# A change to a kernel

A Trainium2 kernel in Tile. Each change is traced through the code before it is run; then its result is given, and at the end why.

## The inputs

From the reference program:

~~~python
kernel_name = 'mk_flamingo_gated_d2_seqx_r4_57d6a2'
~~~

The reference program's inputs, by name, type and shape:

~~~text
x: float32 [8, 512, 512]
ctx_2048: float32 [8, 64, 512]
mask_BxS2_bk0: bool [8, 64]
g_xattn: float32 [2]
g_ffn: float32 [2]
L0_xattn_Wq: float32 [512, 512]
L0_xattn_Wg: float32 [512, 512]
L0_xattn_bg: float32 [512]
L0_xattn_Wkv: float32 [1024, 512]
L0_xattn_Wo: float32 [512, 512]
L0_ffn_proj1: float32 [2048, 512]
L0_ffn_proj1_bias: float32 [2048]
L0_ffn_proj2: float32 [512, 2048]
L0_ffn_proj2_bias: float32 [512]
L0_ffn_gate_w: float32 [512, 8]
L1_ffn_gate_weight: float32 [32, 512]
L1_ffn_gate_up_proj: float32 [32, 384, 512]
L1_ffn_down_proj: float32 [32, 512, 192]
L1_ffn_merge_groups: int32 [32]
L1_ffn_dominant_experts: int32 [8]
~~~

## The kernel

This version passes the check below. Parts that the changes do not touch are left out, as marked.

~~~python
import math
from contextlib import ExitStack
from types import SimpleNamespace
import concourse.bass as bass
import concourse.tile as tile
from concourse import mybir
from concourse._compat import with_exitstack
from concourse.bass import ds, ts
from concourse.masks import make_identity
F32 = mybir.dt.float32
I32 = mybir.dt.int32
U8 = mybir.dt.uint8
# ... lines 13 to 16 left out
PSUM = bass.MemoryType.PSUM
P = 128
B, S, D = 8, 512, 512
M = 64
NT = S // P
NC = D // P
HD = 32
DFF = 2048
NF = DFF // P
E, G, I = 32, 8, 192
NJ = G * I // P
# ... lines 28 to 30 left out
H2 = 256
class Ordered:
    def __init__(self, tc, name, on):
        self._tc, self._engine, self._name, self._on = tc, getattr(tc.nc, name), name, on
# ... lines 35 to 68 left out
):
    in_order = {"tensor", "vector", "scalar", "gpsimd", "sync"}
    nc = SimpleNamespace(**{e: Ordered(tc, e, in_order) for e in in_order})
    stack = ctx.enter_context
    const = stack(tc.tile_pool(name="const", bufs=1))
    work = stack(tc.tile_pool(name="work", bufs=2))
    small = stack(tc.tile_pool(name="small", bufs=2))
    dram = stack(tc.tile_pool(name="dram", bufs=1, space=bass.MemoryType.DRAM))
    phase = ExitStack()
    awork = phase.enter_context(tc.tile_pool(name="attention", bufs=1))
    first = ExitStack()
    start = first.enter_context(tc.tile_pool(name="start", bufs=1))
    ps = phase.enter_context(tc.tile_pool(name="ps", bufs=4, space=PSUM))
    kvp = first.enter_context(tc.tile_pool(name="kvp", bufs=2, space=PSUM))
    bank = {"ps": ps}
    def psum(name):
        return bank["ps"].tile([P, 512], F32, tag="ps", name=name)
    idle_banks = []
    def acc_bank(name):
        if not idle_banks:
            return bank["acc"].tile([P, 2, H2], F32, tag="acc", name=name), None
        n = idle_banks.pop(0)
        return bank["acc"].tile([P, 2, H2], F32, tag=f"acc{n}", name=name, bufs=1), n
    def temp(name):
        return work.tile([P, 512], F32, tag="t2", name=name, bufs=8)
# ... lines 94 to 97 left out
        return work.tile([P, 2, H2], F32, tag="ring", name=name, bufs=RING)
    xs = {}
    between = {
        (ph, b): dram.tile([P, NT, D], F32, tag=f"x_{ph}_{b}", name=f"x_{ph}_{b}")
        for ph in ("ff0", "ff1")
        for b in range(B)
    }
    def load_x(ph, b):
        if ph == "xa0" and b % 4 == 3:
            t = awork.tile([P, NT, D], F32, tag="x4", name=f"x_{ph}{b}")
        else:
            t = work.tile([P, NT, D], F32, tag="x", name=f"x_{ph}{b}", bufs=3)
        if ph == "xa0":
            src = x[ts(b, S), :].rearrange("(t p) d -> p t d", p=P)
        else:
            src = between[ph, b]
        queue = nc.scalar if ph == "xa0" and b > 1 else nc.sync
        queue.dma_start(out=t, in_=src)
        xs[ph, b] = t
    stores = []
    def flush():
        while stores:
            store_x(*stores.pop(0))
    def store_x(ph, b):
        t = xs.pop((ph, b))
        if ph == "ff1":
            for i in range(NT):
                nc.sync.dma_start(out=out[ds(b * S + i * P, P), :], in_=t[:, i, :])
        else:
            nc.scalar.dma_start(out=between[{"xa0": "ff0", "ff0": "ff1"}[ph], b], in_=t)
# ... lines 128 to 131 left out
    def load_kv(what, at):
        for c in range(NC):
            t = ring(f"w_{what}{c}").rearrange("p n f -> p (n f)")
            nc.sync.dma_start(out=t, in_=wkv[ts(c, P), at : at + D])
# ... lines 136 to 146 left out
    for _ in range(6):
# ... lines 148 to 167 left out
    GATE = {"xa0": gate_xa0, "ff0": gate_ff0, "ff1": gate_ff1}
    def work_out_gates():
        nc.vector.tensor_scalar(bg_half, bg_sb, 0.5, None, ALU.mult)
        nc.scalar.activation(gates, gates_in, AF.Tanh)
        nc.vector.tensor_scalar(gates_half, gates, 0.5, None, ALU.mult)
    def combining(eng, w):
        sub = ALU.subtract
        eng.tensor_tensor(w[5], w[3], w[1], sub)
        yield
        eng.tensor_tensor(w[1], w[1], w[0], sub)
        yield
        eng.tensor_tensor(w[4], w[3], w[1], sub)
        yield
        eng.tensor_tensor(w[6], w[2], w[4], sub)
        yield
    def combine(eng, w):
        for _ in combining(eng, w):
            pass
    def open_attention(name):
        t = awork.tile([P, 7, 2, H2], F32, tag=name, name=name)
        return [t[:, k] for k in range(7)]
    w_q, w_g, w_o = (open_attention(n) for n in ("w_q", "w_g", "w_o"))
    for half in range(2):
        for j in range(2):
            rows = wq.rearrange("(c p) f -> p c f", p=P)
            nc.sync.dma_start(out=w_q[2 * half + j], in_=rows[:, ts(half, 2), ts(j, H2)])
    raw_g = []
    for c in range(NC):
        raw_g.append(ring(f"raw_g{c}").rearrange("p n f -> p (n f)"))
        nc.sync.dma_start(out=raw_g[c], in_=wg[ts(c, P), :])
    rows = wo.rearrange("(c h e) f -> c h e f", c=NC, h=NC)
    for j in range(2):
        for h in range(NC):
            nc.sync.dma_start(out=w_o[2 * (h // 2) + j][:, h % 2, :], in_=rows[:, h, :, ts(j, H2)])
    load_x("xa0", 1)
    def order_gate():
        for c in range(NC):
            t = raw_g[c].rearrange("p (c h e) -> p h c e", c=NC, h=NC)
            for j in range(2):
                dst = w_g[2 * (c // 2) + j][:, c % 2, :].rearrange("p (h c e) -> p h c e", h=2, c=NC)
# ... lines 208 to 217 stand in the diff
        for i in range(n)
        for q in range(7)
    }
    picked = []
    def pick_experts():
        for g in range(G):
            picked.append(nc.sync.value_load(de_sb[0:1, g : g + 1], min_val=0, max_val=E - 1))
    def pieces(lo, hi, cut):
        at = lo
        while at < hi:
            end = min(hi, (at // I + 1) * I, (at // cut + 1) * cut)
            yield at // I, at, end
            at = end
    def raw_p1(t, i):
        src = p1.rearrange("(c p) f -> p c f", p=P)
        for half in range(2):
            for j in range(2):
                nc.sync.dma_start(
                    out=t[2 * half + j],
                    in_=src[:, ts(half, 2), DFF // 2 * j + H2 * i : DFF // 2 * j + H2 * (i + 1)],
                )
    def raw_p2(t, i):
        src = p2.rearrange("(c p) f -> p c f", p=P)
        for half in range(2):
            for j in range(2):
                c = NF // 2 * half + 2 * i
                nc.sync.dma_start(out=t[2 * half + j], in_=src[:, c : c + 2, ts(j, H2)])
    def raw_gu(t, i):
        for g, lo, hi in pieces(H2 * i, H2 * (i + 1), H2):
            for j in range(2):
                at = j * I + lo - g * I
                for half in range(2):
                    nc.sync.dma_start(
                        out=t[2 * half + j][:, :, lo - H2 * i : hi - H2 * i],
                        in_=gu[ds(picked[g], 1), ts(half, H2), at : at + hi - lo].rearrange(
# ... lines 253 to 255 left out
    def raw_dn(t, i):
        for g, lo, hi in pieces(512 * i, 512 * (i + 1), P):
            c = lo // P - 4 * i
            for j in range(2):
                nc.sync.dma_start(
                    out=t[2 * (c // 2) + j][lo % P : (hi - 1) % P + 1, c % 2, :],
                    in_=dn[ds(picked[g], 1), lo - g * I : hi - g * I, ts(j, H2)].rearrange(
                        "o i h -> (o i) h"
                    ),
                )
    def build_weights(ph, tile7):
        todo = {
            "ff0": (("up", raw_p1, 4), ("down", raw_p2, 4)),
            "ff1": (("up", raw_gu, 6),),
        }[ph]
        todo = [(kind, raw, i) for kind, raw, n in todo for i in range(n)]
        def load(kind, raw, i):
# ... lines 273 to 278 stand in the diff
            following = load(*todo[n + 1]) if n + 1 < len(todo) else None
            yield from combining(nc.gpsimd, t)
            for q in range(7):
# ... lines 282 to 309 stand in the diff
        mv = small.tile([P, NT, 2], F32, tag="mv", name=f"mv_{tag}")
        if ph == "xa0":
            in_order.add("vector")
        for t in range(NT):
            st = small.tile([P, 6], F32, tag="st", name=f"st_{tag}_{t}")
            nc.vector.bn_stats(st, xb[:, t, :])
            nc.vector.bn_aggr(mv[:, t, :], st)
        if b:
            in_order.discard("vector")
        var = small.tile([P, NT], F32, tag="var", name=f"var_{tag}")
        nc.vector.tensor_scalar(var, mv[:, :, 1], LN_EPS, None, ALU.add)
        rstd = small.tile([P, NT], F32, tag="rstd", name=f"rstd_{tag}")
        nc.gpsimd.tensor_tensor(rstd, var, neg_half, ALU.pow)
        if ph == "xa0" or tag.startswith("ff1") or tag == "ff0_0":
            yield
        if tag.startswith("ff1"):
            yield
        xn = {}
        def norm(t):
            xn[t] = work.tile([P, D], F32, tag="xn", name=f"xn_{tag}_{t}")
            nc.vector.tensor_scalar(
                xn[t], xb[:, t, :], mv[:, t, 0:1], rstd[:, t : t + 1], ALU.subtract, ALU.mult
            )
        def turn(t):
# ... lines 334 to 336 left out
            at = t % 2 * 2 + t // 2 if tag.startswith("ff1") else t
            nc.scalar.copy(xnT[:, :, ts(at, P)], pt)
# ... lines 339 to 353 left out
    turned = [dram.tile([P, NC, M], F32, tag=f"turned{b}", name=f"turned_{b}") for b in range(B)]
    shares = [dram.tile([G * NT, P], F32, tag=f"shares{b}", name=f"shares_{b}") for b in range(B)]
    blocks = {}
    kv = {}
    def keys_values():
        ctxT, k, v, banks = {}, {}, {}, {}
# ... lines 360 to 362 left out
        def transposed(pair):
# ... lines 364 to 366 left out
            ctxT[pair] = start.tile([P, NC, P], F32, tag="ctxT", name=f"ctxT_{pair}", bufs=4)
            nc.scalar.copy(ctxT[pair], pt)
        def projected(what, pair):
            p = banks[what, pair] = psum(f"p{what}_{pair}")
# ... lines 371 to 374 left out
        def taken(what, pair):
            p = banks.pop((what, pair))
            if what == "k":
                k[pair] = start.tile([P, D], F32, tag="k", name=f"k_{pair}", bufs=2)
                features(k[pair], p, f"k_{pair}")
            else:
                nc.scalar.copy(v[pair % 2][:, :, 0:P], p.rearrange("p (c q) -> p c q", q=P))
        def summed(pair):
            p = [kvp.tile([P, NC, H2], F32, tag="kv", name=f"pkv_{2 * pair + r}") for r in range(2)]
            banks["s", pair] = p
            for c in range(NC):
                for r in range(2):
                    rows = ts(r, M)
                    nc.tensor.matmul(
                        p[r][:, c, 0 : P + HD],
                        lhsT=k[pair][rows, ts(c, P)],
                        rhs=v[pair % 2][rows, c, :],
# ... lines 392 to 394 left out
        def kept(pair):
            for r, p in enumerate(banks.pop(("s", pair))):
                b = 2 * pair + r
                summary = awork.tile([P, NC, HD], F32, tag=f"summary{b}", name=f"summary_{b}")
                copy = nc.vector.tensor_copy if r else nc.scalar.copy
                for h in range(NC):
                    copy(summary[ts(h, HD)], p[ts(h, HD), :, ts(h, HD)])
                ksum = awork.tile([P, NC, HD], F32, tag=f"ksum{b}", name=f"ksum_{b}")
                nc.vector.tensor_tensor(
                    ksum, p[:, :, P : P + HD], heads.unsqueeze(1).to_broadcast([P, NC, HD]), ALU.mult
# ... lines 405 to 410 left out
    def features(dst, src, tag):
        shape = [P, *src.shape[1:]]
# ... lines 413 to 415 left out
        nc.scalar.activation(e, src, AF.Relu, scale=-1.0)
# ... lines 417 to 422 left out
    def token_combinations(ph, b, xnT):
        s = work.tile([P, 4, 2, H2], F32, tag="S", name=f"S_{ph}_{b}", bufs=1)
        a11, a12 = xnT[:, 0:2, 0:H2], xnT[:, 2:4, 0:H2]
        a21, a22 = xnT[:, 0:2, H2:S], xnT[:, 2:4, H2:S]
# ... lines 427 to 431 left out
    def prep_ff0(b):
        xnT = yield from normed("ff0", b, f"ff0_{b}")
        xb = xs["ff0", b]
# ... lines 435 to 438 left out
    def cross_attention(b):
        xb = xs["ff1", b]
        c2 = hpool.tile([P, D], F32, tag="ctx", name=f"ctxd_{b}", bufs=2)
# ... lines 442 to 452 left out
        ctxT = hpool.tile([P, NC, M], F32, tag="ctxdT", name=f"ctxdT_{b}", bufs=2)
# ... lines 454 to 550 left out
        for _ in range(4):
# ... lines 552 to 563 left out
    def spread_share(b, i):
        t = hpool.tile([P, 2, S], F32, tag="share", name=f"share_{b}_{i}", bufs=3)
        rows = shares[b].rearrange("(g t) q -> g (t q)", t=NT)
# ... lines 567 to 573 left out
    ORDER = (1, 2, 6, 5, 7, 4, 3)
    SLOT = {1: 0, 2: 2, 3: 3, 4: 6, 5: 1, 6: 4, 7: 5}
    BANK = {1: "x", 6: "x", 7: "x", 4: "x", 5: "w", 3: "w", 2: "z"}
    OPENS, CLOSES = (1, 5, 2), (4, 3, 2)
    class Unit:
        banks: dict
        order, head = ORDER, 5
# ... lines 581 to 592 left out
    class Up(Unit):
        kind = "up"
        def __init__(self, ph, b, i):
            self.ph, self.b, self.i, self.tag = ph, b, i, f"{ph}_{b}_{i}"
            self.banks, self.numbers, self.s = {}, {}, {}
# ... lines 598 to 617 left out
        def after(self, m, p):
# ... lines 619 to 624 left out
            if m == 6:
                held = "scalar" in in_order
                in_order.add("scalar")
                for _ in self.first:
                    pass
                if not held:
                    in_order.discard("scalar")
            if m == 7:
                self.rest(self.part(2, 2, self.banks["w"], self.s[7]))
            if m == 4:
                self.rest(self.part(2, 1, p, None))
            if m == 3:
                self.rest(self.part(1, 2, p, self.s[6]))
        def rest(self, part):
            for _ in part:
                pass
    inner = {}
    def combine_inner(at, prefix=""):
        a11, a12, a21, a22, s1, s2 = (inner[prefix + k][:, at, :] for k in INNER)
        nc.vector.tensor_tensor(s1, a21, a22, ALU.add)
        nc.vector.tensor_tensor(s2, s1, a11, ALU.subtract)
        nc.vector.tensor_tensor(a21, a11, a21, ALU.subtract)
    INNER = ("a11", "a12", "a21", "a22", "s1", "s2")
    def open_inner(ph, b, n):
        for k in INNER:
            inner[k] = hpool.tile([P, n, H2], F32, tag=k, name=f"{k}_{ph}_{b}")
    class Ff0Up(Up):
        def part(self, r, c, p, s):
            if (r, c) == (1, 1) and self.i == 0:
                open_inner("ff0", self.b, NF // 2)
            h = inner[f"a{r}{c}"][:, ts(self.i, 2), :]
            if s is not None:
                nc.vector.tensor_tensor(h, p, s, ALU.add)
                p = h
            yield
            for n in range(2):
                f = NF // 2 * (c - 1) + 2 * self.i + n
                nc.scalar.activation(h[:, n, :], p[:, n, :], AF.Gelu, bias=b1_sb[:, f : f + 1])
            if (r, c) == (1, 2):
                combine_inner(ts(self.i, 2))
    FF1_UNITS = (1, 0, 3, 2, 5, 4)
    class Ff1Up(Up):
        def part(self, r, c, p, s):
            if (r, c) == (1, 1):
                if self.i == FF1_UNITS[0]:
                    open_inner("ff1", self.b, NJ // 2)
                self.g = {}
            if c == 1:
                g = halves(temp(f"g{r}_{self.tag}"))
                th = halves(temp(f"th{r}_{self.tag}"))
                if s is not None:
                    nc.vector.tensor_tensor(g, p, s, ALU.add)
                    p = g
                yield
                nc.scalar.activation(th, p, AF.Tanh, scale=0.5)
                nc.vector.scalar_tensor_tensor(g, th, 1.0, p, ALU.add, ALU.mult)
                share = spread_of[self.b, self.i][:, :, ts(r - 1, H2)]
                nc.vector.tensor_tensor(g, g, share, ALU.mult)
                self.g[r] = g
                if r == 2:
                    h = inner["a2" + "12"[self.i % 2]][:, ts(self.i // 2, 2), :]
                    nc.vector.tensor_tensor(h, self.up22, g, ALU.mult)
            else:
                h = inner[f"a{r}" + "12"[self.i % 2]][:, ts(self.i // 2, 2), :]
                u = halves(temp(f"up{r}_{self.tag}"))
                nc.vector.tensor_tensor(u, p, s, ALU.add)
                if r == 2:
                    self.up22 = u
                else:
                    nc.vector.tensor_tensor(h, u, self.g[1], ALU.mult)
                    if self.i % 2 == 0:
                        combine_inner(ts(self.i // 2, 2))
    class Down(Unit):
        kind, i, prefix = "down", 0, ""
        def __init__(self, ph, b, chunks):
            self.ph, self.b, self.chunks, self.tag, self.banks = ph, b, chunks, f"{ph}_{b}_down", {}
            self.numbers = {}
        def product(self, m, p):
            names = {1: "a11", 2: "a12", 4: "a22", 5: "s1", 6: "s2", 7: "a21", 3: "s2"}
            if m == 1:
                self.inner = {k: inner[self.prefix + k] for k in INNER}
            a = self.inner[names[m]]
            w = self.weights(m)
            for k in range(self.chunks):
                for t in range(2):
                    nc.tensor.matmul(
                        p[:, t, :],
                        lhsT=a[:, k, ts(t, P)],
                        rhs=w[k // 2][:, k % 2, :],
                        **self.mark(m, 2 * k + t),
                    )
        def after(self, m, p):
            xb = xs[self.ph, self.b]
            parts = {1: (1, 1), 2: (1, 1), 6: (1, 2), 7: (2, 2), 4: (2, 1), 3: (1, 2)}
            todo = [(parts[m], p)] if m in parts else []
            if m == 7:
                todo.append(((2, 2), self.banks["w"]))
            for (r, c), src in todo:
                dst = xb[:, ts(r - 1, 2), ts(c - 1, H2)]
                nc.vector.scalar_tensor_tensor(dst, src, GATE[self.ph], dst, ALU.mult, ALU.add)
            if m == 6:
                s2, a12 = self.inner["s2"], self.inner["a12"]
                nc.vector.tensor_tensor(s2, a12, s2, ALU.subtract)
# ... lines 728 to 740 stand in the diff
            if m in self.OPENS:
                two = [acc_bank(f"{name}{k}_{self.tag}") for k in range(2)]
                self.banks[name] = [t.rearrange("p n (h q) -> p (n h) q", q=P) for t, _ in two]
                self.numbers[name] = [n for _, n in two]
            self.product(m, self.banks[name])
# ... lines 746 to 821 stand in the diff
            super().__init__("xa0", b, 0)
            self.tag = f"q{b}"
            self.q = aunits.tile([P, NC, S], F32, tag="q", name=f"q_{b}", bufs=2)
        def weights(self, m):
            return (w_q[SLOT[m]],)
        def part(self, r, c, p, s):
            t = halves(temp(f"qs{r}{c}_{self.tag}"))
            if s is not None:
                nc.vector.tensor_tensor(t, p, s, ALU.add)
            else:
                nc.scalar.copy(t, p)
            p = t
            yield
            features(self.q[:, ts(c - 1, 2), ts(r - 1, H2)], p, f"{r}{c}_{self.tag}")
    class GUp(Up):
        def __init__(self, b):
            super().__init__("xa0", b, 1)
            self.tag = f"g{b}"
            self.th = aunits.tile([P, NC, S], F32, tag="th", name=f"th_{b}")
        def weights(self, m):
            return (w_g[SLOT[m]],)
        def part(self, r, c, p, s):
            dst = self.th[:, ts(c - 1, 2), ts(r - 1, H2)]
            if s is not None:
                nc.vector.tensor_tensor(dst, p, s, ALU.add)
                p = dst
            yield
            for n in range(2):
                f = 2 * (c - 1) + n
                nc.scalar.activation(dst[:, n, :], p[:, n, :], AF.Tanh, bias=bg_half[:, f : f + 1], scale=0.5)
    over = {}
    def denominators(b, q):
        pd = psum(f"pd_{b}")
        for c in range(NC):
            nc.tensor.matmul(pd[ts(c, HD), :], lhsT=kv[b][1][:, c, :], rhs=q[:, c, :], start=True, stop=True)
            in_order.add("tensor")
        in_order.discard("tensor")
        z = temp(f"z_{b}")
        nc.vector.tensor_scalar(z, pd, ATT_EPS, None, ALU.add)
        yield
        for r in range(2):
            nc.vector.reciprocal(z[:, ts(r, H2)], z[:, ts(r, H2)])
            yield
        over[b] = dram.tile([P, S], F32, tag=f"over{b}", name=f"over_{b}")
        nc.sync.dma_start(out=over[b], in_=z)
        yield
    def spread(b):
        rows = over[b].rearrange("(c h k) t -> c k h t", c=NC, k=8)
        over[b] = aunits.tile([P, NC, S], F32, tag="over", name=f"spread_{b}")
        for c in range(NC):
            nc.sync.dma_start(out=over[b][ts(c, HD)], in_=rows[c, 0].partition_broadcast(HD))
    def gated(b, th, half):
        for h in (2 * half, 2 * half + 1):
            nc.vector.scalar_tensor_tensor(
                th[:, h, :], th[:, h, :], 1.0, over[b][:, h, :], ALU.add, ALU.mult
            )
    def numerators(b, q):
        summary = kv[b][0]
        pn = [psum(f"pn{h}_{b}") for h in range(NC)]
        in_order.add("tensor")
        for c in range(NC):
            for h in range(NC):
                rows = ts(h, HD)
                nc.tensor.matmul(
                    pn[h][ts(c, HD), :], lhsT=summary[rows, c, :], rhs=q[rows, c, :], start=True, stop=True
                )
        return pn
    def attended(b, th, pn):
        if b < B - 1:
            a = aunits.tile([P, 2, 2, 2, H2], F32, tag="a", name=f"a_{b}")
# ... lines 892 to 895 left out
        for h in range(NC):
            nc.vector.tensor_tensor(
                a[:, :, h // 2, h % 2, :], halves(th[:, h, :]), halves(pn[h]), ALU.mult
            )
        for k in ("s1", "s2"):
            inner["x" + k] = aunits.tile([P, 2, H2], F32, tag=k, name=f"{k}_xa0_{b}")
        for r in range(2):
            for c in range(2):
                inner[f"xa{r + 1}{c + 1}"] = a[:, r, c]
        combine_inner(slice(0, 2), "x")
    class ODown(Down):
        def __init__(self, b):
            super().__init__("xa0", b, 2)
            self.prefix = "x"
# ... lines 910 to 912 left out
    def steps(units, late=late):
        for u in units:
            for n, m in enumerate(u.order[: u.head]):
                yield u, m
                if n == 0:
                    yield from late
                    late.clear()
            late.extend((u, k) for k in u.order[u.head :])
    work_list = (
        [("xa0", b, prep_xa0(b)) for b in range(B)]
        + [("ff0", b, prep_ff0(b)) for b in range(B)]
        + [("ff1", b, prep_ff1(b)) for b in range(B)]
# ... lines 925 to 950 left out
    next(prep)
# ... lines 952 to 955 left out
    next(prep)
    kept(0)
    next(prep)
    next(prep)
# ... lines 960 to 963 left out
    combine(nc.vector, w_q)
# ... lines 965 to 972 left out
    next(prep)
    summed(3)
    kept(3)
    for _ in prep:
        pass
    set_aside()
    first.close()
    bank["acc"] = phase.enter_context(tc.tile_pool(name="acc", bufs=4, space=PSUM, reuse_waits="tile"))
    aunits = phase.enter_context(tc.tile_pool(name="attention_units", bufs=1, reuse_waits="tile"))
    in_order -= {"tensor", "vector", "scalar"}
    builder = build_weights("ff0", lambda name: [ring(f"raw_{name}_{q}") for q in range(7)])
    done = None
    ticks = iter(range(10**6))
    def tick():
        if next(ticks) % 3 == 2:
            next(builder, None)
    for b in range(B):
        prep = work_list[b + 1][2]
        if b == B // 2 + 1:
            nc.vector.tensor_scalar(b2_sb, b2_sb, gate_ff0, None, ALU.mult)
        q = QUp(b)
        for n, (u, m) in enumerate(steps([q])):
            u.step(m)
            if done and n in (1, 3):
                gated(done[0], done[2], n // 2)
            if b == B - 1 and n == 1:
                load_x("ff0", 0)
# ... lines 1000 to 1002 left out
        if done:
            attended(done[0], done[2], numerators(*done[0:2]))
        g = GUp(b)
        den = denominators(b, q.q)
        for n, (u, m) in enumerate(steps([g])):
# ... lines 1008 to 1010 left out
            if n == 1:
                if b + 2 < B:
                    load_x("xa0", b + 2)
                elif b + 1 == B:
                    load_x("ff0", 1)
            if b == B - 1 and n > 3:
                next(den, None)
            if n == 3 or n > 3 and not done:
                some(prep)
        if not done:
            for _ in den:
                pass
            spread(b)
        if b == B - 1:
            for _ in den:
                pass
            spread(b)
            pn = numerators(b, q.q)
        for n, (u, m) in enumerate(steps([ODown(done[0])] if done else [])):
            u.step(m)
            in_order.discard("tensor")
            if b < B - 1:
                next(den, None)
                if n == 6:
                    spread(b)
            elif n in (1, 2):
                gated(b, g.th, n - 1)
            elif n == 4:
                attended(b, g.th, pn)
            if n in ((0, 1, 3, 5) if b < B - 1 else (4, 5, 6)):
                some(prep)
            tick()
        for _ in prep:
            pass
        done = b, q.q, g.th
    for _ in builder:
# ... lines 1047 to 1054 stand in the diff
    for n in range(B, 3 * B):
        plan += [(u, m, n) for u, m in steps(units_of(*work_list[n][0:2]), later)]
    plan += [(u, m, 3 * B - 1) for u, m in later]
    ring_w = {}
# ... lines 1059 to 1070 stand in the diff
                continue
            key = (u.ph, u.kind, u.b, u.i, m)
            ring_w[key] = []
            for i in [u.i] if u.kind == "up" else range(u.chunks // 2):
                t = ring(f"w_{u.ph}_{u.kind}_{u.b}_{i}_{m}")
# ... lines 1076 to 1085 stand in the diff
    for _ in range(RING):
        next(loads)
    for u, m in [*steps([ODown(B - 1)]), *late]:
        u.step(m)
    late.clear()
    flush()
    phase.close()
    bank.update(
        ps=stack(tc.tile_pool(name="ff_ps", bufs=3, space=PSUM, reuse_waits="tile")),
        acc=stack(tc.tile_pool(name="ff_acc", bufs=1, space=PSUM, reuse_waits="tile")),
    )
    idle_banks += range(5)
    hpool = stack(tc.tile_pool(name="inner", bufs=1, reuse_waits="tile"))
    router_sb = hpool.tile([P, NC, E], F32, tag="router_w", name="router_sb")
    nc.gpsimd.dma_start(out=router_sb, in_=router.rearrange("(c p) e -> p c e", p=P))
    of_group = hpool.tile([P, G, E], F32, tag="of_group", name="of_group")
    mg_i = hpool.tile([P, E], I32, tag="mg_i", name="mg_i")
    nc.gpsimd.dma_start(out=mg_i, in_=mg.rearrange("e o -> o e").partition_broadcast(P))
    mg_f = hpool.tile([P, E], F32, tag="mg_f", name="mg_f")
    def groups():
        nc.vector.tensor_copy(mg_f, mg_i)
        for g in range(G):
# ... lines 1108 to 1124 stand in the diff
    for u, m, n in plan:
        if n != at:
            if n == 2 * B:
                in_order.clear()
            if at is not None and n < 3 * B:
                for _ in work_list[n][2]:
# ... lines 1131 to 1138 stand in the diff
        for _ in range(tiles_of(u, m)):
            next(loads, None)
# ... lines 1141 to 1159 stand in the diff
        if n == B + 2 and k == 10:
            groups()
        if k == 20 and n + 2 < 3 * B:
            load_x(*work_list[n + 2][0:2])
        prep = work_list[n + 1][2]
        if held:
            if u.kind == "down" and u.b == work_list[n][1] and m == u.order[ahead]:
                for _ in prep:
                    pass
            continue
        ahead = 1 if n < 2 * B else 3
        until = sum(p == n for _, _, p in plan) - 7 + ahead
        count = steps_of(*work_list[n + 1])
        if k * count // until > (k - 1) * count // until:
            held = next(prep, None) == "last"
    while pending:
        pending.pop(0)()
    flush()
def kernel(**inputs):
    import numpy as np
    import concourse.bacc as bacc
    from concourse.bass_utils import run_bass_kernel_spmd
    a = {k: np.asarray(v) for k, v in inputs.items()}
    laid_out = {
# ... lines 1184 to 1194 left out
        "b1": a["L0_ffn_proj1_bias"].reshape(NF, P).T,
# ... lines 1196 to 1205 left out
    for name, v in laid_out.items():
        v = np.ascontiguousarray(v)
        arrays[f"in_{name}"] = v
        args.append(
            nc.dram_tensor(f"in_{name}", v.shape, U8 if v.dtype == bool else mybir.dt.from_np(v.dtype), kind="ExternalInput").ap()
        )
    args.append(nc.dram_tensor("out", (B * S, D), F32, kind="ExternalOutput").ap())
# ... lines 1213 to 1216 left out
~~~

## The check

Each version is built for the chip and then run in the instruction-level simulator with its race detector on. The run must end, and the outputs must be finite and agree with the reference within bounds. A version can fail by a data race, a semaphore race, a deadlock, NaN or inf, wrong values, a read of memory that it has not written, or a refusal by the build. The simulator fills memory that was never written with NaN and refuses most reads of bytes that still belong to an earlier tile. Tile gives a tile its slot at its first write; tiles of one tag take their slots in the order in which the code first writes them, while other ready work may be reordered; a deadlock over slots is found when the kernel is built.

## Change 1, to the kernel above

~~~diff
--- before.py
+++ after.py
@@ -208,10 +208,16 @@
                 nc.scalar.copy(dst, t[:, ts(j, 2)])
         combine(nc.gpsimd, w_g)
         combine(nc.gpsimd, w_o)
-    SPLIT_ORDER = (2, 4, 1, 6, 5, 7, 3)
+    SPLIT_ORDER = {"ff0": (1, 4, 2, 6, 5, 7, 3), "ff1": (2, 4, 1, 6, 5, 7, 3)}
+    SPLIT_CHUNKS = {"ff0": NF // 4, "ff1": NJ // 4}
     SPLIT_INNER = (1, 2, 4, 5, 6, 7, 3)
-    SPLIT_CHUNKS = NJ // 4
-    stream = dram.tile([P, 7, 7, SPLIT_CHUNKS, P], F32, tag="stream", name="stream")
+    SPLIT_SLOT = {1: 0, 6: 1, 2: 2, 3: 3, 4: 4, 5: 5, 7: 6}
+    ONCE = 2
+    stream = {
+        ph: dram.tile([P, 7, 7, n, P], F32, tag=f"stream_{ph}", name=f"stream_{ph}")
+        for ph, n in SPLIT_CHUNKS.items()
+    }
+    streamed = set()
     store = {
         (ph, kind, i, q): dram.tile([P, 2, H2], F32, tag=f"{ph}_{kind}{i}_{q}", name=f"{ph}_{kind}{i}_{q}")
         for ph, kind, n in (("ff0", "up", 4), ("ff0", "down", 4), ("ff1", "up", 6))
@@ -273,6 +279,15 @@
             t = tile7(f"{ph}_{kind}{i}")
             raw(t, i)
             return t
+        if ph == "ff1":
+            for kind, raw, i in todo:
+                t = load(kind, raw, i)
+                yield
+                yield from in_twos(combining(nc.gpsimd, t))
+                for q in range(7):
+                    nc.sync.dma_start(out=store[ph, kind, i, q], in_=t[q])
+                yield
+            return
         t = load(*todo[0])
         yield
         for n, (kind, raw, i) in enumerate(todo):
@@ -282,28 +297,38 @@
                 nc.sync.dma_start(out=store[ph, kind, i, q], in_=t[q])
             yield
             t = following
-        if ph == "ff1":
-            yield from build_stream(tile7)
-    def build_stream(tile7):
-        place = [SPLIT_ORDER.index(m) for m in (1, 5, 2, 3, 6, 7, 4)]
-        for i in range(SPLIT_CHUNKS):
-            t = tile7(f"ff1_down{i}")
-            w = [t[k] for k in place]
-            raw_dn(w, i)
-            yield
-            yield from combining(nc.gpsimd, w)
-            t = buildp_view(t)
-            more = buildp_view(tile7(f"ff1_split{i}"))
-            m = {
-                1: t[:, :, 0, 0], 5: t[:, :, 0, 1], 2: t[:, :, 1, 0], 3: t[:, :, 1, 1],
-                6: more[:, :, 0, 0], 7: more[:, :, 0, 1], 4: more[:, :, 1, 0],
-            }
-            for dst, a, b in ((7, 3, 5), (5, 5, 1), (6, 3, 5), (4, 2, 6)):
-                nc.gpsimd.tensor_tensor(m[dst], m[a], m[b], ALU.subtract)
+    def in_twos(steps):
+        for n, _ in enumerate(steps):
+            if n % 2:
                 yield
-            for n, k in enumerate(SPLIT_INNER):
-                nc.sync.dma_start(out=stream[:, :, n, i, :], in_=m[k])
-            yield
+    def build_stream(ph, raw, tile7):
+        place = [SPLIT_ORDER[ph].index(m) for m in (1, 5, 2, 3, 6, 7, 4)]
+        for i in range(SPLIT_CHUNKS[ph]):
+            t = tile7(f"{ph}_down{i}")
+            w = [t[:, k] for k in place]
+            raw(w, i)
+            yield
+            yield from in_twos(combining(nc.gpsimd, w))
+            b = t.rearrange("p k n (h q) -> p k n h q", q=P)
+            b11, b12, b21, b22 = (b[:, :, n, h] for n in range(2) for h in range(2))
+            def keep(m, w):
+                nc.sync.dma_start(out=stream[ph][:, :, SPLIT_INNER.index(m), i, :], in_=w)
+            sub = ALU.subtract
+            for m, w in ((1, b11), (2, b21), (3, b22)):
+                keep(m, w)
+            yield
+            nc.gpsimd.tensor_tensor(b12, b12, b11, sub)
+            keep(5, b12)
+            yield
+            nc.gpsimd.tensor_tensor(b22, b22, b12, sub)
+            keep(6, b22)
+            yield
+            nc.gpsimd.tensor_tensor(b21, b21, b22, sub)
+            nc.gpsimd.tensor_tensor(b11, b22, b11, sub)
+            keep(4, b21)
+            keep(7, b11)
+            yield
+        streamed.add(ph)
     def normed(ph, b, tag):
         xb = xs[ph, b]
         xnT = work.tile([P, NC, S], F32, tag="xnT", name=f"xnT_{tag}")
@@ -728,13 +753,13 @@
             if m == 3:
                 stores.append((self.ph, self.b))
     class SplitDown(Unit):
-        kind, i = "down", 0
-        order, head = SPLIT_ORDER, 6
+        kind, i, head = "down", 0, 6
         BANK = {2: "z", 4: "v", 1: "x", 6: "x", 7: "x", 5: "w", 3: "w"}
         OPENS, CLOSES = (2, 4, 1, 5), (2, 4, 7, 3)
         NAMES = {1: "a11", 2: "a12", 4: "a22", 5: "s1", 6: "s2", 7: "a21", 3: "s2"}
-        def __init__(self, ph, b, chunks):
-            self.ph, self.b, self.chunks, self.tag, self.banks = ph, b, chunks, f"{ph}_{b}_down", {}
+        def __init__(self, ph, b):
+            self.ph, self.b, self.tag, self.banks = ph, b, f"{ph}_{b}_down", {}
+            self.chunks, self.order = SPLIT_CHUNKS[ph], SPLIT_ORDER[ph]
             self.combined, self.numbers = {}, {}
         def step(self, m):
             name = self.BANK[m]
@@ -746,76 +771,110 @@
             self.after(m, self.banks[name])
             if m in self.CLOSES:
                 idle_banks.extend(self.numbers[name])
+            n = self.order.index(m) + 1
+            if n < 7:
+                self.combine(self.order[n])
         def quarters(self, m):
             a = inner[self.NAMES[m]].rearrange("p (k n) (t q) -> p t n k q", n=2, q=P)
-            return {f"{t + 1}{n + 1}": a[:, t, n] for t in range(2) for n in range(2)}
+            return [a[:, t, n] for t in range(2) for n in range(2)]
         def combine(self, m):
-            a = self.quarters(m)
-            s = second.tile([P, 4, self.chunks, P], F32, tag="split", name=f"split{m}_{self.tag}", bufs=2)
-            nc.vector.tensor_tensor(s[:, 0], a["21"], a["22"], ALU.add)
-            nc.vector.tensor_tensor(s[:, 1], s[:, 0], a["11"], ALU.subtract)
-            nc.vector.tensor_tensor(s[:, 2], a["11"], a["21"], ALU.subtract)
-            nc.vector.tensor_tensor(s[:, 3], a["12"], s[:, 1], ALU.subtract)
+            a11, a12, a21, a22 = self.quarters(m)
+            s = [
+                splits.tile([P, self.chunks, P], F32, tag="split", name=f"split{m}{k}_{self.tag}", bufs=7)
+                for k in range(4)
+            ]
+            nc.vector.tensor_tensor(s[0], a21, a22, ALU.add)
+            nc.vector.tensor_tensor(s[1], s[0], a11, ALU.subtract)
+            nc.vector.tensor_tensor(s[2], a11, a21, ALU.subtract)
+            nc.vector.tensor_tensor(s[3], a12, s[1], ALU.subtract)
             self.combined[m] = s
         def product(self, m, p):
-            a, s = self.quarters(m), self.combined.pop(m)
+            (a11, a12, _, a22), s = self.quarters(m), self.combined.pop(m)
             w = ring_w[self.ph, self.kind, self.b]
-            operand = {1: a["11"], 2: a["12"], 4: a["22"], 5: s[:, 0], 6: s[:, 1], 7: s[:, 2], 3: s[:, 3]}
+            operand = {1: a11, 2: a12, 4: a22, 5: s[0], 6: s[1], 7: s[2], 3: s[3]}
+            opened = set() if m in self.OPENS else {0, 1}
             for n, k in enumerate(SPLIT_INNER):
                 for c in range(self.chunks):
-                    at = (SPLIT_ORDER.index(m) * 7 + n) * self.chunks + c
+                    at = (self.order.index(m) * 7 + n) * self.chunks + c
+                    bank, place = divmod(SPLIT_SLOT[k], 4)
                     nc.tensor.matmul(
-                        p[n // 4][:, n % 4, :],
+                        p[bank][:, place, :],
                         lhsT=operand[k][:, c, :],
                         rhs=w[at // 4][:, ts(at % 4, P)],
-                        start=m in self.OPENS and n % 4 == 0 and c == 0,
+                        start=bank not in opened,
                         stop=True,
                         skip_group_check=True,
                     )
+                    opened.add(bank)
+        def joined(self, m):
+            def onto(k, by):
+                return lambda: nc.vector.tensor_tensor(m(k), m(k), m(by), ALU.add)
+            rows = slice(SPLIT_SLOT[2], SPLIT_SLOT[3] + 1), slice(SPLIT_SLOT[4], SPLIT_SLOT[5] + 1)
+            first = m(slice(SPLIT_SLOT[1], SPLIT_SLOT[6] + 1))
+            ops = [onto(6, 1), onto(7, 6), onto(6, 5)]
+            ops.append(lambda: nc.vector.tensor_tensor(m(rows[0]), m(rows[0]), first, ALU.add))
+            return [*ops, onto(4, 7), onto(5, 7)], [m(r) for r in rows]
+        def gated(self, dst, src):
+            nc.vector.scalar_tensor_tensor(dst, src, GATE[self.ph], dst, ALU.mult, ALU.add)
+        def at_once(self, m, p, parts):
+            t = [temp(f"part{m}{k}_{self.tag}").rearrange("p (s q) -> p s q", q=P) for k in range(2)]
+            nc.scalar.copy(t[0], p[0])
+            nc.scalar.copy(t[1][:, 0:3], p[1][:, 0:3])
+            def places(k):
+                if isinstance(k, slice):
+                    return t[k.start // 4][:, k.start % 4 : k.start % 4 + 2].rearrange("p s q -> p (s q)")
+                return t[SPLIT_SLOT[k] // 4][:, SPLIT_SLOT[k] % 4]
+            ops, rows = self.joined(places)
+            for op in ops:
+                op()
+            xb = xs[self.ph, self.b]
+            for r, c in parts:
+                for n in range(2):
+                    self.gated(xb[:, 2 * (r - 1) + n, ts(c - 1, H2)], rows[n])
         def after(self, m, p):
-            if m == SPLIT_ORDER[0]:
-                t = second.tile([P, 7, 4, P], F32, tag="sums", name=f"sums_{self.tag}")
-                self.sums = {(r + 1, c + 1): t[:, :, 2 * r + c, :] for r in range(2) for c in range(2)}
-                self.all_sums = t
+            if m == 6:
+                nc.vector.tensor_tensor(inner["s2"], inner["a12"], inner["s2"], ALU.subtract)
+            if self.ph == "ff0":
+                parts = {1: [(1, 1)], 2: [(1, 1)], 4: [(2, 1)], 6: [(1, 2)], 3: [(1, 2)], 5: [(2, 2)]}
+                self.at_once(m, p, parts.get(m, [(2, 2), (2, 1)]))
+                if m == 3:
+                    stores.append((self.ph, self.b))
+                return
+            if m == self.order[0]:
+                self.sums = second.tile([P, 4, 7, P], F32, tag="sums", name=f"sums_{self.tag}")
             def first(part):
-                nc.scalar.copy(self.sums[part][:, 0:4], p[0])
-                nc.scalar.copy(self.sums[part][:, 4:7], p[1][:, 0:3])
+                nc.scalar.copy(self.sums[:, part, 0:4], p[0])
+                nc.scalar.copy(self.sums[:, part, 4:7], p[1][:, 0:3])
             def more(part):
                 for at, src in ((slice(0, 4), p[0]), (slice(4, 7), p[1][:, 0:3])):
-                    dst = self.sums[part][:, at]
+                    dst = self.sums[:, part, at]
                     nc.vector.tensor_tensor(dst, src, dst, ALU.add)
             if m in (2, 4, 6, 5):
-                first({2: (1, 1), 4: (2, 1), 6: (1, 2), 5: (2, 2)}[m])
+                first({2: 0, 4: 2, 6: 1, 5: 3}[m])
             if m == 7:
-                more((2, 2))
-                more((2, 1))
+                more(3)
+                more(2)
             if m in (1, 3):
-                more({1: (1, 1), 3: (1, 2)}[m])
-            if m == 6:
-                nc.vector.tensor_tensor(inner["s2"], inner["a12"], inner["s2"], ALU.subtract)
+                more({1: 0, 3: 1}[m])
             last = self.b == B - 1
             if m == 3:
-                pending.extend(self.whole(0, 1) if last else self.whole(None, None))
+                pending.extend(self.whole(ds(1, 1) if last else slice(0, 4)))
             if m == 1 and last:
-                pending.extend(self.whole(0, 0))
+                pending.extend(self.whole(ds(0, 1)))
             if m == 7 and last:
-                pending.extend(self.whole(1, None))
-        def whole(self, r, c):
-            x5 = xs[self.ph, self.b].rearrange("p (t r) (c h q) -> p t h (r c) q", t=2, c=2, q=P)
-            at = slice(0, 4) if r is None else ts(r, 2) if c is None else ds(2 * r + c, 1)
-            m = {k: self.all_sums[:, n, at] for n, k in enumerate(SPLIT_INNER)}
-            def onto(k, by):
-                return lambda: nc.vector.tensor_tensor(m[k], m[k], m[by], ALU.add)
-            def out_of(k, t, h):
-                dst = x5[:, t, h, at]
-                return lambda: nc.vector.scalar_tensor_tensor(dst, m[k], GATE[self.ph], dst, ALU.mult, ALU.add)
-            def done():
-                if (r, c) in ((None, None), (0, 1)):
-                    stores.append((self.ph, self.b))
-            return [
-                onto(6, 1), out_of(1, 0, 0), out_of(2, 0, 0), onto(5, 6), out_of(5, 0, 1), out_of(3, 0, 1),
-                out_of(5, 1, 1), out_of(7, 1, 1), onto(7, 6), out_of(7, 1, 0), out_of(4, 1, 0), done,
-            ]
+                pending.extend(self.whole(slice(2, 4)))
+        def whole(self, at):
+            def places(k):
+                if isinstance(k, slice):
+                    return self.sums[:, at, k].rearrange("p a s q -> p a (s q)")
+                return self.sums[:, at, SPLIT_SLOT[k]]
+            ops, rows = self.joined(places)
+            x4 = xs[self.ph, self.b].rearrange("p (t r) (c y) -> p t (r c) y", t=2, c=2)
+            for n in range(2):
+                ops.append(lambda n=n: self.gated(x4[:, n, at], rows[n]))
+            if at != ds(0, 1) and at != slice(2, 4):
+                ops.append(lambda: stores.append((self.ph, self.b)))
+            return ops
     class QUp(Up):
         ph, i = "xa0", 0
         def __init__(self, b):
@@ -1047,8 +1106,8 @@
         pass
     def units_of(ph, b):
         if ph == "ff0":
-            return [Ff0Up(ph, b, i) for i in range(4)] + [Down(ph, b, NF // 2)]
-        return [Ff1Up(ph, b, i) for i in FF1_UNITS] + [SplitDown(ph, b, NJ // 4)]
+            return [Ff0Up(ph, b, i) for i in range(4)] + [Down(ph, b, NF // 2) if b < ONCE else SplitDown(ph, b)]
+        return [Ff1Up(ph, b, i) for i in FF1_UNITS] + [SplitDown(ph, b)]
     pending = []
     later = []
     plan = []
@@ -1059,12 +1118,13 @@
     def load_steps():
         for u, m, _ in plan:
             if isinstance(u, SplitDown):
-                flat = stream.rearrange("p a b c q -> p (a b c q)")
+                assert u.ph in streamed
+                flat = stream[u.ph].rearrange("p a b c q -> p (a b c q)")
                 w = ring_w.setdefault((u.ph, u.kind, u.b), [])
-                while 4 * len(w) < (SPLIT_ORDER.index(m) + 1) * 7 * SPLIT_CHUNKS:
+                while 4 * len(w) < (u.order.index(m) + 1) * 7 * u.chunks:
                     at = 4 * P * len(w)
                     t = ring(f"w_{u.ph}_{u.kind}_{u.b}_{len(w)}").rearrange("p n f -> p (n f)")
-                    n = min(4 * P, 49 * SPLIT_CHUNKS * P - at)
+                    n = min(4 * P, 49 * u.chunks * P - at)
                     nc.sync.dma_start(out=t[:, 0:n], in_=flat[:, at : at + n])
                     w.append(t)
                     yield
@@ -1076,10 +1136,10 @@
                 nc.sync.dma_start(out=t, in_=store[u.ph, u.kind, i, SLOT[m]])
                 ring_w[key].append(t)
                 yield
-    down_of = {u.b: u for u, _, _ in plan if isinstance(u, SplitDown)}
+    down_of = {(u.ph, u.b): u for u, _, _ in plan if isinstance(u, SplitDown)}
     def tiles_of(u, m):
         if isinstance(u, SplitDown):
-            n, of = SPLIT_ORDER.index(m), 7 * SPLIT_CHUNKS
+            n, of = u.order.index(m), 7 * u.chunks
             return -(-of * 7 // 4) - of * 6 // 4 if n == 6 else of * (n + 1) // 4 - of * n // 4
         return 1 if u.kind == "up" else u.chunks // 2
     loads = load_steps()
@@ -1108,17 +1168,17 @@
             nc.vector.tensor_scalar(of_group[:, g, :], mg_f, float(g), None, ALU.is_equal)
     in_order &= {"sync"}
     build = ExitStack()
-    buildp = build.enter_context(tc.tile_pool(name="build", bufs=2, reuse_waits="tile"))
-    seven = {}
-    def build_tiles(name):
-        t = buildp.tile([P, 7, 2, H2], F32, tag="build", name=f"build_{name}")
-        parts = [t[:, q] for q in range(7)]
-        seven[id(parts[0])] = t
-        return parts
-    def buildp_view(parts):
-        return seven[id(parts[0])].rearrange("p k n (h q) -> p k n h q", q=P)
+    splits = stack(tc.tile_pool(name="splits", bufs=1, reuse_waits="tile"))
+    buildp = build.enter_context(tc.tile_pool(name="build", bufs=1, reuse_waits="tile"))
+    def build_tile(name):
+        return buildp.tile([P, 7, 2, H2], F32, tag="build", name=f"build_{name}")
     pick_experts()
-    builder = build_weights("ff1", build_tiles)
+    again = build_stream("ff0", raw_p2, build_tile)
+    def build_second():
+        yield from build_weights("ff1", lambda name: [build_tile(name)[:, q] for q in range(7)])
+        yield from build_stream("ff1", raw_dn, build_tile)
+    builder = build_second()
+    ticks = 0
     def steps_of(ph, b, _):
         return 5 if ph == "ff0" else 24
     at, held = None, False
@@ -1131,8 +1191,7 @@
                     pass
             at, k, held = n, 0, False
         if n == 2 * B and k == 0:
-            for _ in builder:
-                pass
+            assert next(builder, None) is None and "ff1" in streamed
             build.close()
             second = stack(tc.tile_pool(name="second", bufs=1, reuse_waits="tile"))
         u.step(m)
@@ -1141,19 +1200,19 @@
         for _ in range(4):
             if pending:
                 pending.pop(0)()
-        if isinstance(u, Ff1Up) and u.i == FF1_UNITS[-1]:
-            if m in (2, 7):
-                down_of[u.b].combine({2: 2, 7: 4}[m])
-            if m == 3:
-                down_of[u.b].combine(1)
-        if isinstance(u, SplitDown) and m in (4, 1, 6, 5, 7):
-            u.combine(SPLIT_ORDER[SPLIT_ORDER.index(m) + 1])
+        if isinstance(u, Ff1Up) and u.i == FF1_UNITS[-1] and m == 2:
+            down_of["ff1", u.b].combine(2)
+        if isinstance(u, Ff0Up) and u.i == 3 and m == 7 and u.b >= ONCE:
+            down_of["ff0", u.b].combine(1)
         k += 1
         if k == 6:
             flush()
         if u.kind == "up" and u.ph == "ff1" and m == 5 and u.i < 4:
             spread_share(u.b, FF1_UNITS[FF1_UNITS.index(u.i) + 2])
-        if k % 4 == 0:
+        ticks += 1
+        if ticks % 2 == 0 and "ff0" not in streamed:
+            next(again, None)
+        elif ticks % 4 == 0:
             next(builder, None)
         if n + 1 == 3 * B:
             continue
~~~

### Trace

1. Hunks in order.
- `SPLIT_ORDER` and `SPLIT_CHUNKS` become per phase, `SPLIT_SLOT` and `ONCE` are new, and `stream` becomes two DRAM tiles.
- `build_weights("ff1")` loads one tile at a time. `build_stream` takes a phase and updates its four quarters in place.
- `SplitDown` also serves ff0 for b >= 2. It gets four `split` tiles per step (bufs=7), a new PSUM slot order, start flags per bank, `joined`, `at_once`, and `sums` as [P,4,7,P].
- `load_steps`, `tiles_of` and `down_of` become per phase.
- Pool `splits` is new, `build` drops to bufs=1, and builder pacing uses `ticks`.

2. Does the in-place build give the old weights? `w` is the tile indexed by `place`, and `combining` leaves 7, 5, 6, 4 in w[5], w[1], w[4], w[6]. Inside, b12' = b12-b11 (5) and b22' = b22-b12' (6). Then b21' = b21-b22' (4), and b11' = b22'-b11 = b22-b12 (7). The old code formed 7 as b22-b12, so they agree. The DMAs `keep(1)`, `keep(2)` and `keep(3)` read b11, b21 and b22 before the overwrites. Tile records those reads as WAR edges, so each overwrite waits for the DMA's completion.

3. Chunk mapping for ff0: `raw_p2` at i loads chunks 8*half+2i and the next. `quarters` splits eight chunks as (k n) with n=2, so k=i and n=parity, which matches `b[:, :, n, h]`. SPLIT_CHUNKS is 4 for ff0 and NJ//4 = 3 for ff1.

4. Is the ff0 stream complete before `assert u.ph in streamed`? One chunk yields 1+2+4 = 7 times, so four chunks yield 28 times. The 29th `next(again)` adds "ff0", at tick 58. In ring tiles, b=0 takes 28 + 7*4 = 56, b=1 takes 56, and the ups of b=2 take 28. The first SplitDown tile is number 138, counting from 0, because the late steps 4 and 3 of unit 3 come after it. After 58 steps about 56+23 = 79 tiles are replaced, a few more or less for late steps. The assert would need a ring of about 60 tiles of 2 KiB. The value of `RING` is left out, but 120 KiB cannot fit beside six inner tiles (48 KiB), x (24), xnT (16), S (8), t2 (16) and build plus splits (28), which already take 140 of roughly 208 KiB. The assert holds.

5. Does the second builder finish? It runs at ticks 60, 64, and so on. Its weights yield 6*(1+2+1) = 24 times and its stream 3*7 = 21 times, so the 46th call ends it at tick 240. Block B has 33 steps, B+1 has 35, B+2 has 36 (head 6 leaves one late step), and five more have 35. That is 279 steps when n becomes 2B. The assert sees an exhausted generator and "ff1" present. The ff1 `store` writes end by the 24th or 25th call, near tick 156, well before ff1 loads begin.

6. Ring counts: for ff0, 28 operands per m make 7 tiles, and `tiles_of` gives 7 for n<6 and 49-42 = 7 at n=6. For ff1 the total is ceil(147/4) = 37, and the last load is cut by `min`.

7. PSUM starts: for an opening m, k=1 goes to slot 0 in bank 0 with start, then k=2 goes to slot 2 without. Next k=4 goes to slot 4 in bank 1 with start, then 5 (slot 5), 6 (bank 0, slot 1), 7 (slot 6) and 3 (slot 3). The Trainium skill's PSUM page says a start clears the bits of the whole bank, and later matmuls overwrite where bits are clear. Each bank starts once before any other data, so no partial sum is lost. For m = 6, 7, 3 `opened` is {0,1}, so they accumulate.

8. Bank count: at SplitDown's first ff0 step, the last Up still holds x and w (2), and Split x adds 2, giving 4 of 5. Later x+v, x+z and x+w each make 4. A late m=3 holds 2, with 1 for the next Up's x. `idle_banks` never runs dry.

9. Outer algebra for ff0: 1 and 2 go to (1,1). Bank x after 6 holds 1+6 for (1,2), and w after 5 goes to (2,2). Bank x after 7 goes to (2,2) and (2,1), 4 goes to (2,1), and w after 3 holds 5+3 for (1,2). That is Winograd's recombination. In `joined`, m6+=m1, m7+=m6, m6+=m5, [2,3]+=[1,6], 4+=7, 5+=7; the four quarters come out right. `at_once` copies to temps first, so PSUM stays intact, and slot 7, never written, is never read.

10. Are operands final when combined? For ff0, `combine(1)` follows m=7 of unit 3; `self.first` was drained at m=6, so a11 is complete. Step 1 then calls `combine(4)`: a22 was drained at m=7. The late Up steps 4 and 3 finish a21, a12, s1, s2. Only then come `combine(2)` after step 4 and `combine(6)` after step 2. `after(6)` rewrites s2 after its product is issued, and `combine(3)` follows step 7. For ff1, `combine(2)` needs a12 of unit 5, whose late steps precede m=2 of unit 4. `combine(4)` reads a22 of unit 5, and `combine(1)` follows step 4, after unit 4's late m=3. The late product 3 reads the global `inner` after only the next unit's m=1. The printed part of `Up.after` drains the first part at m=6; the line creating it is left out.

11. Can seven split slots deadlock? Two sets want eight. The fourth new tile waits for the old s[0], whose last reader is k=5 of a product already issued. No reader there waits on the new tile.

12. Space: the ff0 stage has 7*2048 = 14336 bytes for splits and 14336 for build, equal to the former 2*14336. The ff1 stage has 14336 plus sums 14336, again 28672, against the old peak of 28672. No growth of the peak.

13. `whole`: `x4` merges r (stride 512) with c (stride 256), and parts 0..3 are 2r+c; rows are [P,n,256] on both sides. The store condition uses `at != ds(0, 1)`. If `ds` objects compared by identity, b=7 would be queued for store twice and `xs.pop` would raise a KeyError. The helper's equality is not printed; value equality gives one store, after m=3.

14. No printed line leads to a failure. The riskiest new access is SplitDown's reading of the ff0 stream and of partly built inner tiles. It is closed by tick 58 against tile 138 and by the late-step order. What stays open is the equality of `ds` results. The forecast is a pass.

Verdict before the run: it passes the check (chance of passing: 82 in 100).

### Result

The version deadlocked.

~~~text
DeadlockException: Deadlock detected!
Tile ctxd_2_10094 (needed by I-10095, InstDMACopy from kernel.py::468) is waiting for a slot of tag 'ctx' of pool 'inner' (bufs=2); all of that tag's slots are held by ctxd_0_8174, ctxd_1_9119.
Tile ctxdT_2_10104 (needed by I-10105, InstDMACopy from kernel.py::479) is waiting for a slot of tag 'ctxdT' of pool 'inner' (bufs=2); all of that tag's slots are held by ctxdT_0_8184, ctxdT_1_9129.
Tile build_ff1_up0_3838 (needed by I-3844, InstDMACopy from kernel.py::40) is waiting for a slot of tag 'build' of pool 'build' (bufs=1); all of that tag's slots are held by build_ff1_up0_3836.
Tile S_ff0_3_4594 (needed by I-4595, InstTensorTensor from kernel.py::452) is waiting for a slot of tag 'S' of pool 'work' (bufs=1); all of that tag's slots are held by S_ff0_2_3940.
If the tiles on a line above must be live at the same time, raise bufs= for their tag or give some of them another tag.
  line 1272, in kernel: with tile.TileContext(nc) as tc:
~~~

## Trying a fix

On the `build` line, `build_ff1_up0_3838` waits while `build_ff1_up0_3836` holds the only slot. Both bear the name of one load. Change 1 passes `lambda name: [build_tile(name)[:, q] for q in range(7)]`, which calls `build_tile` anew for every q, so one `t` in `build_weights` is seven tiles. The removed `build_tiles` made one tile and sliced it. `raw_gu` writes t[0], then t[2]; `combining` and the stores need t[0] still alive, so its slot is never freed for the second tile. That DMA is on `nc.sync`, which stays in order, so the weight loads behind it stop as well; the `S`, `ctx` and `ctxdT` lines likely follow from that. A repair can slice one tile seven times. Seven slots would cost seven times the space. `build_stream` already takes one tile per chunk, and the ff0 lambda's seven separate `ring` tiles are intended.

~~~diff
--- before.py
+++ after.py
@@ -1176,5 +1176,8 @@
     again = build_stream("ff0", raw_p2, build_tile)
     def build_second():
-        yield from build_weights("ff1", lambda name: [build_tile(name)[:, q] for q in range(7)])
+        def seven_parts(name):
+            t = build_tile(name)
+            return [t[:, q] for q in range(7)]
+        yield from build_weights("ff1", seven_parts)
         yield from build_stream("ff1", raw_dn, build_tile)
     builder = build_second()
~~~

Each ff1 load now takes one `build` tile, and for its slot the next load's DMAs wait only for combining and stores written before them. The tile keeps its size and bufs=1, so no space is added and the yield counts stay. Because the deadlock came when the context closed, both asserts and the last store had already passed in tracing. What remains is a slot wait or race that the stalled sync queue hid; the split products give little reason to expect one. Chance of passing: 88 in 100.

The patched version passed the check.

The passed run confirms that slicing one tile cures the fault; the patched version was not run on a chip. It adds no order and gives up no part of change 1: `build` keeps bufs=1 and both streams stay. The forecast's tracing argument holds, since the message comes from leaving the `TileContext`. The code shows no second place to mend. The link to the `S`, `ctx` and `ctxdT` lines rested partly on left-out code, and was called likely.

## Why change 1 failed

The deciding rule is that a tile takes its slot at its first write and gives it back only after its last use, so tiles of one tag that must be live together need as many slots as there are tiles. That a slot is taken at the first write comes from the check's text; for tiles that must be live at the same time the message asks for more bufs or for another tag for some of them. Before the change the removed helper called `buildp.tile` once, outside its comprehension, and the tag had two slots, so one load and the following one fitted.

On a chip. The build stops while the instructions are being ordered, so no program exists and nothing reaches a chip.

The trace in hindsight. No step visited the lambda in `build_second`. Step 1 noted that `build` drops to bufs=1, but its sentence that `build_weights("ff1")` loads one tile at a time is false for change 1: each load made seven tiles. Step 5 counted the yields of `build_weights` rightly but took for granted that each load gets its slot. Step 12's 14336 bytes of build are right, since bufs=1 fixes the size of the tag however many tiles are created, but the sum says nothing about how many must be live at once. Writing the comprehension out for q = 0 and q = 1 would have shown two calls of `build_tile` with one name.

Step 11 tested slots only for `split`, so step 14's "No printed line leads to a failure" was unsupported. Step 13 left the equality of `ds` results open. The patched version keeps `at != ds(0, 1)` and passes; by step 13's own argument a second store of b=7 would have raised a KeyError, so the comparison does no harm here.

To carry over. When a change rewrites a helper that hands out views of a tile, expand each comprehension and count the `tile()` calls per use against the tag's bufs; a call inside the element expression allocates once per element.
